# A change to a kernel

A Trainium2 kernel in raw Bass. Each change is traced through the code before it is run; then its result is given, and at the end why.

## The inputs

From the reference program:

~~~python
kernel_name = 'mk_vit_tower_d1_tok_img1024_r4_c116bf'
~~~

The reference program's inputs, by name, type and shape:

~~~text
x: float32 [64, 3, 64, 64]
L0_tok_W: float32 [256, 768]
L0_tok_b: float32 [256]
L0_tok_pos_emb: float32 [16, 256]
L0_attn_W_q: float32 [256, 256]
L0_attn_W_dkv: float32 [256, 64]
L0_attn_W_uk: float32 [64, 256]
L0_attn_W_uv: float32 [64, 256]
L0_attn_W_o: float32 [256, 256]
L0_attn_ln_gamma: float32 [64]
L0_attn_ln_beta: float32 [64]
L0_ffn_gate_w: float32 [8, 256]
L0_ffn_gate_bias: float32 [8]
L0_ffn_w1: float32 [8, 256, 256]
L0_ffn_w3: float32 [8, 256, 256]
L0_ffn_w2: float32 [8, 256, 256]
L0_ffn_sw1: float32 [512, 256]
L0_ffn_sw3: float32 [512, 256]
L0_ffn_sw2: float32 [256, 512]
~~~

## The kernel

This version passes the check below. Parts that the changes do not touch are left out, as marked.

~~~python
from contextlib import ExitStack
import numpy as np
import concourse.bass as bass
from concourse import mybir
F32 = mybir.dt.float32
I32 = mybir.dt.int32
ALU = mybir.AluOpType
ACT = mybir.ActivationFunctionType
AX = mybir.AxisListType
P = 128
IMAGES, CH, IMG, PS = 64, 3, 64, 16
NP = IMG // PS
T = NP * NP
D = 256
KD = D // P
FEAT = CH * PS * PS
KF = FEAT // P
HEADS, HD = 16, 16
HALF = 2
HPH = HEADS // HALF
LAT = 64
TOKENS = IMAGES * T
TILES = TOKENS // P
IPT = P // T
QG = 32
IPG = P // QG
GROUPS = IPT // IPG
E, INTER, TOPK = 8, 256, 2
KI = INTER // P
SINTER = 2 * INTER
KS = SINTER // P
SLOT_TILES = TOKENS * TOPK // P + E
EPS = 1e-5
RING = 4
BLOCKS = SLOT_TILES // RING
C_ID = 0
C_TRI = C_ID + P
C_ONE = C_TRI + P
C_CQ = C_ONE + P
C_SQ = C_CQ + HD
C_CK = C_SQ + HD
C_SK = C_CK + HD
C_CAUSAL = C_SK + HD
C_LT = C_CAUSAL + T
C_THR = C_LT + E * E
C_TILE = C_THR + E
C_MHALF = C_TILE + SLOT_TILES
C_HEAD = C_MHALF + 1
C_END = C_HEAD + HPH
R_POS = 0
R_B = R_POS + D
R_GAM = R_B + D
R_BET = R_GAM + LAT
R_BIAS = R_BET + LAT
R_END = R_BIAS + E
def bc(ap, n, at):
    pairs = [list(x) for x in ap.ap]
    shape = list(ap.shape)
    out = ap.unsqueeze(at)
    shape.insert(at, n)
    return out.broadcast_to(shape)
def later(i):
    return not isinstance(i, int) or i > 0
def build(nc, xp, w_emb, w_qd, w_kv, w_o, w_gs, w_s2, w_e13, w_e2, rows, consts, meta0, table0, out):
    ctx = ExitStack()
    with ctx:
        def sb(name, shape, dt=F32):
            return ctx.enter_context(nc.sbuf_tensor(name, shape, dt))
        def sem(name):
            return ctx.enter_context(nc.semaphore(name))
        bank = [ctx.enter_context(nc.psum_tensor(f"bank{i}", [P, 512], F32)) for i in range(8)]
        pj = [bank[0:2], bank[2:4]]
        at = [bank[4:6], bank[6:8]]
        xn_rows = nc.dram_tensor("xn_rows", (TOKENS, D), F32).ap()
        table = nc.dram_tensor("slot_table", (P * SLOT_TILES, 4), I32).ap()
        y_rows = nc.dram_tensor("y_rows", (TOKENS * TOPK + P * SLOT_TILES, D), F32).ap()
# ... lines 77 to 84 left out
        cst = sb("cst", [P, C_END])
        row = sb("row", [P, R_END])
        ident = cst[:, C_ID:C_ID + P]
        xt = [sb(f"xt{u}", [P, KF, P]) for u in (0, 1)]
        posb = sb("posb", [P, D])
        st = [sb(f"st{u}", [P, 40]) for u in (0, 1)]
        xn = [sb(f"xn{u}", [P, D]) for u in (0, 1)]
        xnT = [sb(f"xnT{u}", [P, KD * P]) for u in (0, 1)]
# ... lines 93 to 100 left out
        latT = [sb(f"latT{u}", [LAT, P]) for u in (0, 1)]
        qT = [sb(f"qT{u}", [P, HALF * P + QG - T]) for u in (0, 1)]
        pT = [sb(f"pT{u}", [P, GROUPS * HALF * P]) for u in (0, 1)]
        kx = [sb(f"kx{u}", [P, HALF * IPT, HPH, T]) for u in (0, 1)]
# ... lines 105 to 107 left out
        on = [sb(f"on{u}", [P, GROUPS * D]) for u in (0, 1)]
        sx = [sb(f"sx{u}", [P, 3, GROUPS * HEADS]) for u in (0, 1)]
        oT = [sb(f"oT{u}", [P, KD * P]) for u in (0, 1)]
        xn2 = [sb(f"xn2{u}", [P, D]) for u in (0, 1)]
        gxT = [sb(f"gxT{u}", [P, KD * P]) for u in (0, 1)]
        xn2T = sb("xn2T", [P, TILES, KD * P])
        acc = sb("acc", [P, TILES, D])
# ... lines 115 to 118 left out
        G = TILES * E
# ... lines 120 to 139 left out
        names = """ld_const ld_emb ld_qd ld_kv ld_o ld_s ld_e ld_init x_in0 x_in1 padded posb_ok
            emb h_ok h_stat h_aggr h_var h_rstd xn_ok xnT_ps xnT_ok qlat
            qc_ok qs_ok qr_ok l_stat l_aggr l_var l_rstd l_norm l_gam lat_ok latT_ps latT_ok qT_ps qT_ok
            k_ps kc_ok ks_ok kr_ok vT_ps vT_ok kT_ps kx_ok vx_ps vx_ok
            s_ps s_mask s_max s_sub s_exp s_sum s_rec pT_ps pT_ok pv_ps on_ok oT_ps oT_ok o_ps h2_ok
            h2_stat h2_aggr h2_var h2_rstd xn2_ok xn2T_ps xn2T_ok xn2T_kept xn2_out g_ps lg_ok
            sh_ps sh_tanh sh_gate sh_ok hsT_ps hsT_ok z_ps acc_ok
            route d_max d_exp cnt_ps routed scattered tab_in et_ok
            gat0 gat1 gat2 gat3 xgT_ps xgT_ok eh_ps e_tanh e_gate eh_ok ehT_ps ehT_ok y_ps y_ok
            sct0 sct1 sct2 sct3 yg0 yg1 yg2 yg3 f_add f_ok out_a out_b""".split()
        s = {n: sem(n) for n in names}
        x_in = (s["x_in0"], s["x_in1"])
        gat = [s[f"gat{r}"] for r in range(RING)]
        sct = [s[f"sct{r}"] for r in range(RING)]
        yg_in = [s[f"yg{r}"] for r in range(4)]
        PAIRS = TILES // 2
        steps_of = {"d": 0}
        block = ctx.enter_context(nc.Block())
        def heads(ap):
            return ap.rearrange("p (h j d) -> p h j d", h=HEADS, j=2)
        def by_head(ap):
            return ap.rearrange("p (h e) -> p h e", e=HD)
        @block.sync
        def _(sp):
            sp.dma_start(xt[0][:], xp[0]).then_inc(x_in[0], 16)
            sp.dma_start(cst[:], consts).then_inc(s["ld_const"], 16)
            sp.dma_start(row[:], rows).then_inc(s["ld_const"], 16)
            sp.dma_start(wqd[:], w_qd).then_inc(s["ld_qd"], 16)
            sp.dma_start(wkv[:], w_kv).then_inc(s["ld_kv"], 16)
            def patches(g, u):
                sp.wait_ge(s["emb"], g + 1)
                sp.dma_start(xt[u][:], xp[g + 2]).then_inc(x_in[u], 16)
            def rows_out(g, u):
                sp.wait_ge(s["xn2_ok"], g + 1)
                sp.dma_start(xn_rows[bass.ds(g * P, P), :], xn2[u][:]).then_inc(s["xn2_out"], 16)
            for u in (0, 1):
                patches(u, u)
            sp.dma_start(wo[:], w_o).then_inc(s["ld_o"], 16)
            sp.dma_start(wgs[:], w_gs).then_inc(s["ld_s"], 16)
            sp.dma_start(ws2[:], w_s2).then_inc(s["ld_s"], 16)
            sp.dma_start(table, table0).then_inc(s["ld_init"], 16)
            sp.dma_start(meta[:], meta0).then_inc(s["ld_init"], 16)
            for i in range(PAIRS):
                for u in (0, 1):
                    if i < PAIRS - 2:
                        patches(2 * i + 2 + u, u)
                for u in (0, 1):
                    rows_out(2 * i + u, u)
            sp.wait_ge(s["scattered"], 16 * TOPK * TILES)
            sp.dma_start(tb[:], table.rearrange("(p j) c -> p j c", p=P)).then_inc(s["tab_in"], 16)
            for r in range(RING):
                sp.wait_ge(sct[r], 16 * BLOCKS)
            y_tok = y_rows[0:TOKENS * TOPK, :].rearrange("(g p k) d -> p g k d", p=P, k=TOPK)
            for r in range(4):
                sp.dma_start(yg[r], y_tok[:, 2 * r:2 * r + 2]).then_inc(yg_in[r], 16)
            for g in range(0, TILES, 2):
                sp.wait_ge(s["f_ok"], g // 2 + 1)
                sp.dma_start(out[g * P:(g + 1) * P, :], acc[:, g, :]).then_inc(s["out_a"], 16)
            sp.wait_ge(s["out_a"], 16 * PAIRS)
            sp.wait_ge(s["out_b"], 16 * PAIRS)
        @block.gpsimd
        def _(pool):
            for u in (0, 1):
                nc.gpsimd.memset(qT[u][:, HALF * P:], 0.0).then_inc(s["padded"], 1)
            def rstd(u, g, src, tag):
                pool.wait_ge(s[tag + "_var"], g + 1)
                nc.gpsimd.tensor_tensor(st[u][:, src + 1:src + 2], st[u][:, src:src + 1], cst[:, C_MHALF:C_MHALF + 1],
                                        ALU.pow).then_inc(s[tag + "_rstd"], 1)
            def body(i, proj=True, attn=True):
                b = [2 * i, 2 * i + 1]
                a = [2 * i + 2, 2 * i + 3]
                if proj:
                    rstd(0, a[0], 8, "h")
                    rstd(1, a[1], 8, "h")
                    rstd(0, a[0], 20, "l")
                    rstd(1, a[1], 20, "l")
                if attn:
                    rstd(0, b[0], 32, "h2")
                    rstd(1, b[1], 32, "h2")
            pool.wait_ge(s["ld_const"], 32)
            body(-1, attn=False)
            body(0)
            with pool.Fori(1, PAIRS - 1) as i:
                body(i)
            body(PAIRS - 1, proj=False)
            pool.wait_ge(s["routed"], 1)
            pool.wait_ge(s["ld_init"], 32)
            for c in range(TOPK * TILES):
                nc.gpsimd.indirect_dma_start(
                    out=table, out_offset=bass.IndirectOffsetOnAxis(ap=ki[:, 3, c:c + 1], axis=0),
                    in_=meta[:, c, :], in_offset=None).then_inc(s["scattered"], 16)
            pool.wait_ge(s["tab_in"], 16)
            pool.wait_ge(s["xn2_out"], 16 * TILES)
            def gather(j):
                nc.gpsimd.indirect_dma_start(
                    out=xg[j % RING], out_offset=None, in_=xn_rows,
                    in_offset=bass.IndirectOffsetOnAxis(ap=tb[:, j, 0:1], axis=0)).then_inc(gat[j % RING], 16)
            def scatter(j):
                pool.wait_ge(s["y_ok"], j + 1)
                nc.gpsimd.indirect_dma_start(
                    out=y_rows, out_offset=bass.IndirectOffsetOnAxis(ap=tb[:, j, 1:2], axis=0),
# ... lines 241 to 251 left out
        def _(act):
            act.dma_start(wemb[:], w_emb).then_inc(s["ld_emb"], 16)
            act.dma_start(xt[1][:], xp[1]).then_inc(x_in[1], 16)
            def copy(dst, src, ready, at, done):
                act.wait_ge(s[ready], at)
                nc.scalar.copy(dst, src).then_inc(s[done], 1)
            def v_blocks(u, g):
                act.wait_ge(s["padded"], 2)
                act.wait_ge(s["vT_ps"], g + 1)
                for hd in range(HPH):
                    m = nc.scalar.activation(vxT[u][:, :, hd, :], pj[u][0][:, 0:D].rearrange("p (a k) -> p a k", k=T),
                                             ACT.Copy, scale=cst[:, C_HEAD + hd:C_HEAD + hd + 1])
                m.then_inc(s["vT_ok"], 1)
            def vx_round(u, g, r):
                copy(vx[u][:, 4 * r:4 * r + 4, :].rearrange("p a b -> p (a b)"), pj[u][1 - r % 2][:],
                     "vx_ps", 4 * g + r + 1, "vx_ok")
            def exp(u, g):
                act.wait_ge(s["s_sub"], g + 1)
                nc.scalar.activation(sc[u][:], sc[u][:], ACT.Exp).then_inc(s["s_exp"], 1)
            def pT_copy(u, g):
                copy(pT[u][:], at[u][1][:], "pT_ps", g + 1, "pT_ok")
            def oT_copy(u, g):
                copy(oT[u][:].rearrange("p (i q) -> p i q", q=T), at[u][1][:].rearrange("p (i q) -> p i q", q=QG)[:, :, 0:T],
                     "oT_ps", g + 1, "oT_ok")
            def body(i, proj=True, attn=True, extra=None):
                b = [2 * i, 2 * i + 1]
                a = [2 * i + 2, 2 * i + 3]
                if attn:
                    exp(0, b[0])
                if proj:
                    copy(xnT[0][:], pj[0][1][:, 0:D], "xnT_ps", a[0] + 1, "xnT_ok")
                if attn:
                    pT_copy(0, b[0])
                    exp(1, b[1])
                if proj:
                    copy(xnT[1][:], pj[1][1][:, 0:D], "xnT_ps", a[1] + 1, "xnT_ok")
                if attn:
                    pT_copy(1, b[1])
                if proj:
                    copy(latT[0][:], pj[0][1][0:LAT, 0:P], "latT_ps", a[0] + 1, "latT_ok")
                if attn:
                    oT_copy(0, b[0])
                if proj:
                    copy(latT[1][:], pj[1][1][0:LAT, 0:P], "latT_ps", a[1] + 1, "latT_ok")
                    v_blocks(0, a[0])
                if attn:
                    oT_copy(1, b[1])
                    copy(gxT[0][:], at[0][1][:, 0:D], "xn2T_ps", b[0] + 1, "xn2T_ok")
                    nc.scalar.copy(xn2T[:, b[0], :], at[0][1][:, 0:D]).then_inc(s["xn2T_kept"], 1)
                if proj:
                    copy(qT[0][:, 0:D], pj[0][1][:, 0:D], "qT_ps", a[0] + 1, "qT_ok")
                    v_blocks(1, a[1])
                    for r in range(4):
                        vx_round(0, a[0], r)
                if attn:
                    copy(gxT[1][:], at[1][1][:, 0:D], "xn2T_ps", b[1] + 1, "xn2T_ok")
                    nc.scalar.copy(xn2T[:, b[1], :], at[1][1][:, 0:D]).then_inc(s["xn2T_kept"], 1)
                if proj:
                    copy(qT[1][:, 0:D], pj[1][1][:, 0:D], "qT_ps", a[1] + 1, "qT_ok")
                    for r in range(4):
                        vx_round(1, a[1], r)
            body(-1, attn=False)
            for e in range(E):
                act.dma_start(we13[:, e, :], w_e13[e]).then_inc(s["ld_e"], 16)
                act.dma_start(we2[:, e, :], w_e2[e]).then_inc(s["ld_e"], 16)
            body(0)
            with act.Fori(1, PAIRS - 1) as i:
                body(i)
            body(PAIRS - 1, proj=False)
            def shared(g):
                u = g % 2
                act.wait_ge(s["sh_ps"], g + 1)
                nc.scalar.activation(th[u][:], bank[2 * u][:], ACT.Tanh, scale=0.5).then_inc(s["sh_tanh"], 1)
            def shared_T(g):
                copy(hsT[g % 2][:], bank[4 + g % 2][:], "hsT_ps", g + 1, "hsT_ok")
            act.wait_ge(s["d_max"], 1)
            nc.scalar.activation(rt[:, 0, :], rt[:, 0, :], ACT.Exp).then_inc(s["d_exp"], 1)
            shared(0)
# ... lines 330 to 367 left out
        def _(dve):
            dve.wait_ge(s["ld_const"], 32)
            nc.vector.tensor_tensor(posb[:], row[:, R_POS:R_POS + D], row[:, R_B:R_B + D], ALU.add).then_inc(s["posb_ok"], 1)
            def stats(u, g, src, col, ready, tag):
                dve.wait_ge(s["posb_ok"], 1)
                dve.wait_ge(s[ready], g + 1)
                nc.vector.bn_stats(st[u][:, col:col + 6], src).then_inc(s[tag + "_stat"], 1)
                dve.wait_ge(s["posb_ok"], 1)
                dve.wait_ge(s[tag + "_stat"], g + 1)
                nc.vector.bn_aggr(st[u][:, col + 6:col + 8], st[u][:, col:col + 6]).then_inc(s[tag + "_aggr"], 1)
                dve.wait_ge(s[tag + "_aggr"], g + 1)
                nc.vector.tensor_scalar(st[u][:, col + 8:col + 9], st[u][:, col + 7:col + 8], EPS, None,
                                        ALU.add).then_inc(s[tag + "_var"], 1)
            def normed(u, g, dst, src, col, tag, done):
                dve.wait_ge(s[tag + "_rstd"], g + 1)
                nc.vector.tensor_scalar(dst, src, st[u][:, col + 6:col + 7], st[u][:, col + 9:col + 10],
                                        ALU.subtract, ALU.mult).then_inc(s[done], 1)
            def embedded(u, g):
                dve.wait_ge(s["emb"], g + 1)
                nc.vector.tensor_tensor(acc[:, g, :], pj[u][0][:, 0:D], posb[:], ALU.add).then_inc(s["h_ok"], 1)
                stats(u, g, acc[:, g, :], 0, "h_ok", "h")
            def latent(u, g):
                normed(u, g, lat[u][:], pj[u][0][:, D:D + LAT], 12, "l", "l_norm")
                dve.wait_ge(s["l_norm"], g + 1)
                nc.vector.tensor_tensor(latg[u][:], lat[u][:], row[:, R_GAM:R_GAM + LAT], ALU.mult).then_inc(s["l_gam"], 1)
                dve.wait_ge(s["l_gam"], g + 1)
                nc.vector.tensor_tensor(lat[u][:], latg[u][:], row[:, R_BET:R_BET + LAT], ALU.add).then_inc(s["lat_ok"], 1)
            def rope(u, g, ps, c, sn, r, ccol, scol, tag):
                for dst, col, ok in ((c, ccol, tag + "c_ok"), (sn, scol, tag + "s_ok")):
                    nc.vector.tensor_tensor(dst[u][:].rearrange("p (h e) -> p h e", h=HEADS),
                                            ps.rearrange("p (h e) -> p h e", h=HEADS),
                                            bc(cst[:, col:col + HD], HEADS, 1), ALU.mult).then_inc(s[ok], 1)
                dve.wait_ge(s[tag + "s_ok"], g + 1)
                for j in (0, 1):
                    nc.vector.tensor_tensor(heads(r[u][:])[:, :, j, :], heads(c[u][:])[:, :, j, :],
                                            heads(sn[u][:])[:, :, 1 - j, :], ALU.add).then_inc(s[tag + "r_ok"], 1)
            def rope_q(u, g):
                rope(u, g, pj[u][0][:, 0:D], qc, qs, qr, C_CQ, C_SQ, "q")
            def rope_k(u, g):
                dve.wait_ge(s["k_ps"], g + 1)
                rope(u, g, pj[u][1][:, 0:D], kc, ks, kr, C_CK, C_SK, "k")
            def k_blocks(u, g):
                dve.wait_ge(s["kT_ps"], g + 1)
                for hf in range(HALF):
                    kT = pj[u][0][:, hf * P:(hf + 1) * P].rearrange("p (i k) -> p i k", k=T)
                    of = bc(bc(cst[:, C_HEAD:C_HEAD + HPH], T, 2), IPT, 1)
                    nc.vector.tensor_tensor(kx[u][:, hf * IPT:(hf + 1) * IPT], bc(kT, HPH, 2), of,
                                            ALU.mult).then_inc(s["kx_ok"], 1)
            def softmax1(u, g):
                sc3, mx = by_head(sc[u][:]), sx[u][:, 0, :]
                dve.wait_ge(s["s_ps"], g + 1)
                nc.vector.tensor_tensor(sc3, by_head(at[u][0][:]), bc(cst[:, C_CAUSAL:C_CAUSAL + T], GROUPS * HEADS, 1),
                                        ALU.add).then_inc(s["s_mask"], 1)
                dve.wait_ge(s["s_mask"], g + 1)
                nc.vector.tensor_reduce(mx, sc3, AX.X, ALU.max).then_inc(s["s_max"], 1)
                dve.wait_ge(s["s_max"], g + 1)
                nc.vector.tensor_tensor(sc3, sc3, bc(mx, T, 2), ALU.subtract).then_inc(s["s_sub"], 1)
            def softmax2(u, g):
                dve.wait_ge(s["s_exp"], g + 1)
                nc.vector.tensor_reduce(sx[u][:, 1, :], by_head(sc[u][:]), AX.X, ALU.add).then_inc(s["s_sum"], 1)
                dve.wait_ge(s["s_sum"], g + 1)
                nc.vector.reciprocal(sx[u][:, 2, :], sx[u][:, 1, :]).then_inc(s["s_rec"], 1)
            def attended(u, g):
                dve.wait_ge(s["s_rec"], g + 1)
                dve.wait_ge(s["pv_ps"], g + 1)
                nc.vector.tensor_tensor(by_head(on[u][:]), by_head(at[u][0][:]), bc(sx[u][:, 2, :], HD, 2), ALU.mult)\
                    .then_inc(s["on_ok"], 1)
            def residual(u, g):
                dve.wait_ge(s["o_ps"], g + 1)
                nc.vector.tensor_tensor(acc[:, g, :], at[u][0][:, 0:D], acc[:, g, :], ALU.add).then_inc(s["h2_ok"], 1)
                stats(u, g, acc[:, g, :], 24, "h2_ok", "h2")
            def norm2(u, g, i):
                if later(i):
                    dve.wait_ge(s["xn2_out"], 32 * i)
                normed(u, g, xn2[u][:], acc[:, g, :], 24, "h2", "xn2_ok")
            def logits(u, g):
                dve.wait_ge(s["g_ps"], g + 1)
                nc.vector.tensor_copy(lg[:, g, :], at[u][0][:, 0:E]).then_inc(s["lg_ok"], 1)
            def body(i, proj=True, attn=True):
                b = [2 * i, 2 * i + 1]
                a = [2 * i + 2, 2 * i + 3]
                if proj:
                    embedded(0, a[0])
                if attn:
                    softmax1(0, b[0])
                if proj:
                    normed(0, a[0], xn[0][:], acc[:, a[0], :], 0, "h", "xn_ok")
                    embedded(1, a[1])
                if attn:
                    softmax2(0, b[0])
                    softmax1(1, b[1])
                if proj:
                    normed(1, a[1], xn[1][:], acc[:, a[1], :], 0, "h", "xn_ok")
                    stats(0, a[0], pj[0][0][:, D:D + LAT], 12, "qlat", "l")
                if attn:
                    softmax2(1, b[1])
                if proj:
                    latent(0, a[0])
                if attn:
                    attended(0, b[0])
                if proj:
                    stats(1, a[1], pj[1][0][:, D:D + LAT], 12, "qlat", "l")
                    rope_q(0, a[0])
                    latent(1, a[1])
                if attn:
                    attended(1, b[1])
                    residual(0, b[0])
                if proj:
                    rope_k(0, a[0])
                if attn:
                    norm2(0, b[0], i)
                if proj:
                    rope_q(1, a[1])
                if attn:
                    residual(1, b[1])
                if proj:
                    rope_k(1, a[1])
                if attn:
                    norm2(1, b[1], i)
                if proj:
                    k_blocks(0, a[0])
                if attn:
                    logits(0, b[0])
                if proj:
                    k_blocks(1, a[1])
                if attn:
                    logits(1, b[1])
            dve.wait_ge(s["posb_ok"], 1)
            body(-1, attn=False)
            body(0)
            with dve.Fori(1, PAIRS - 1) as i:
                body(i)
            body(PAIRS - 1, proj=False)
            def shared(g):
                u = g % 2
                dve.wait_ge(s["sh_tanh"], g + 1)
                nc.vector.scalar_tensor_tensor(hs[u][:], th[u][:], 1.0, bank[2 * u][:], ALU.add, ALU.mult).then_inc(s["sh_gate"], 1)
                dve.wait_ge(s["sh_gate"], g + 1)
                nc.vector.scalar_tensor_tensor(hs[u][:], hs[u][:], 0.5, bank[2 * u + 1][:], ALU.mult, ALU.mult).then_inc(s["sh_ok"], 1)
            def shared_add(g):
                dve.wait_ge(s["z_ps"], g + 1)
# ... lines 509 to 514 left out
            def e3(ap):
                return ap.rearrange("p (g e) -> p g e", e=E)
# ... lines 517 to 605 left out
        def _(pe):
            def product(dst, pairs):
                for n, (a, b) in enumerate(pairs):
                    m = nc.tensor.matmul(dst, a, b, start=n == 0, stop=n == len(pairs) - 1)
                return m
            def transposed(dst, src, blocks, done):
                for b in range(blocks):
                    m = nc.tensor.transpose(dst[:, b * P:(b + 1) * P], src[:, b * P:(b + 1) * P], ident)
                m.then_inc(s[done], 1)
            def blocks_of(t, n):
                return [t[:, k * P:(k + 1) * P] for k in range(n)]
            def embed(u, g, i):
                pe.wait_ge(x_in[u], 16 * (i + 2))
                if later(i + 1):
                    pe.wait_ge(s["vx_ok"], 8 * i + 8)
                product(pj[u][0][:, 0:D], [(xt[u][:, k, :], wemb[:, k, :]) for k in range(KF)]).then_inc(s["emb"], 1)
            def xn_t(u, g):
                pe.wait_ge(s["xn_ok"], g + 1)
                transposed(pj[u][1], xn[u], KD, "xnT_ps")
            def q_latent(u, g):
                pe.wait_ge(s["xnT_ok"], g + 1)
                product(pj[u][0][:, 0:D + LAT], list(zip(blocks_of(xnT[u], KD), [wqd[:, k, :] for k in range(KD)])))\
                    .then_inc(s["qlat"], 1)
            def latent_t(u, g):
                pe.wait_ge(s["padded"], 2)
                pe.wait_ge(s["lat_ok"], g + 1)
                nc.tensor.transpose(pj[u][1][0:LAT, 0:P], lat[u][:], ident).then_inc(s["latT_ps"], 1)
            def keys(u, g):
                pe.wait_ge(s["latT_ok"], g + 1)
                product(pj[u][1][:, 0:D], [(latT[u][:], wkv[:, 0:D])]).then_inc(s["k_ps"], 1)
            def values_t(u, g):
                pe.wait_ge(s["qs_ok"], g + 1)
                for hf in range(HALF):
                    m = product(pj[u][0][:, hf * P:(hf + 1) * P], [(wkv[:, D + hf * P:D + (hf + 1) * P], latT[u][:])])
                m.then_inc(s["vT_ps"], 1)
            def q_t(u, g):
                pe.wait_ge(s["qr_ok"], 2 * (g + 1))
                pe.wait_ge(s["ks_ok"], g + 1)
                transposed(pj[u][1], qr[u], HALF, "qT_ps")
            def k_t(u, g):
                pe.wait_ge(s["kr_ok"], 2 * (g + 1))
                pe.wait_ge(s["vT_ok"], g + 1)
                transposed(pj[u][0], kr[u], HALF, "kT_ps")
            def values(u, g):
                for r in range(4):
                    if r == 0:
                        pe.wait_ge(s["qT_ok"], g + 1)
                    elif r == 1:
                        pe.wait_ge(s["kx_ok"], 2 * (g + 1))
                    else:
                        pe.wait_ge(s["vx_ok"], 4 * g + r - 1)
                    for q in range(4):
                        m = nc.tensor.transpose(pj[u][1 - r % 2][:, q * P:(q + 1) * P],
                                                vxT[u][:, 4 * r + q].rearrange("p h k -> p (h k)"), ident)
                    m.then_inc(s["vx_ps"], 1)
            def by_image(b, queries, blocks):
                for hf in range(HALF):
                    for gr in range(GROUPS):
                        c = (hf * GROUPS + gr) * P
                        for n in range(IPG):
                            im = gr * IPG + n
                            m = nc.tensor.matmul(b[n * QG:(n + 1) * QG, c:c + P], queries(hf, im), blocks(hf * IPT + im),
                                                 start=True, stop=True, tile_position=(0, n * QG))
                return m
            def scores(u, g, i):
                pe.wait_ge(s["kx_ok"], 2 * (g + 1))
                pe.wait_ge(s["qT_ok"], g + 1)
                if later(i):
                    pe.wait_ge(s["lg_ok"], 2 * i)
                by_image(at[u][0], lambda hf, im: qT[u][:, hf * P + im * T:hf * P + im * T + QG],
                         lambda n: kx[u][:, n].rearrange("p h k -> p (h k)")).then_inc(s["s_ps"], 1)
            def exps_t(u, g):
                pe.wait_ge(s["s_exp"], g + 1)
                transposed(at[u][1], sc[u], GROUPS * HALF, "pT_ps")
            def attend(u, g):
                pe.wait_ge(s["pT_ok"], g + 1)
                pe.wait_ge(s["vx_ok"], 4 * g + 4)
                by_image(at[u][0], lambda hf, im: pT[u][:, hf * GROUPS * P + im * QG:hf * GROUPS * P + (im + 1) * QG],
                         lambda n: vx[u][:, n, :]).then_inc(s["pv_ps"], 1)
            def attended_t(u, g):
                pe.wait_ge(s["on_ok"], g + 1)
                transposed(at[u][1], on[u], GROUPS * HALF, "oT_ps")
            def o_proj(u, g):
                pe.wait_ge(s["oT_ok"], g + 1)
                product(at[u][0][:, 0:D], list(zip(blocks_of(oT[u], KD), [wo[:, k, :] for k in range(KD)]))).then_inc(s["o_ps"], 1)
            def xn2_t(u, g):
                pe.wait_ge(s["xn2_ok"], g + 1)
                transposed(at[u][1], xn2[u], KD, "xn2T_ps")
            def gate(u, g):
                pe.wait_ge(s["xn2T_ok"], g + 1)
                product(at[u][0][:, 0:P], list(zip(blocks_of(gxT[u], KD), [wgs[:, k, 0:P] for k in range(KD)]))).then_inc(s["g_ps"], 1)
            def body(i, proj=True, attn=True):
                b = [2 * i, 2 * i + 1]
                a = [2 * i + 2, 2 * i + 3]
                if attn:
                    scores(0, b[0], i)
                if proj:
                    embed(0, a[0], i)
                if attn:
                    scores(1, b[1], i)
                if proj:
                    embed(1, a[1], i)
                    xn_t(0, a[0])
                if attn:
                    exps_t(0, b[0])
                if proj:
                    q_latent(0, a[0])
                    xn_t(1, a[1])
                if attn:
                    attend(0, b[0])
                    exps_t(1, b[1])
                if proj:
                    q_latent(1, a[1])
                    latent_t(0, a[0])
                if attn:
                    attend(1, b[1])
                    attended_t(0, b[0])
                if proj:
                    keys(0, a[0])
                    latent_t(1, a[1])
                    values_t(0, a[0])
                if attn:
                    o_proj(0, b[0])
                    attended_t(1, b[1])
                if proj:
                    keys(1, a[1])
                if attn:
                    o_proj(1, b[1])
                    xn2_t(0, b[0])
                if proj:
                    q_t(0, a[0])
                    values_t(1, a[1])
                    k_t(0, a[0])
                if attn:
                    gate(0, b[0])
                if proj:
                    q_t(1, a[1])
                    values(0, a[0])
                if attn:
                    xn2_t(1, b[1])
                if proj:
                    k_t(1, a[1])
                if attn:
                    gate(1, b[1])
                if proj:
                    values(1, a[1])
            pe.wait_ge(s["ld_const"], 32)
            pe.wait_ge(s["ld_emb"], 16)
            pe.wait_ge(s["ld_qd"], 16)
            pe.wait_ge(s["ld_kv"], 16)
            body(-1, attn=False)
            pe.wait_ge(s["ld_o"], 16)
            pe.wait_ge(s["ld_s"], 32)
            body(0)
            with pe.Fori(1, PAIRS - 1) as i:
                body(i)
            body(PAIRS - 1, proj=False)
            def shared_up(g):
                u = g % 2
                if g >= 2:
                    pe.wait_ge(s["sh_ok"], g - 1)
                for n in (0, 1):
                    m = product(bank[2 * u + n][:], [(xn2T[:, g, k * P:(k + 1) * P], wgs[:, k, E + n * SINTER:E + (n + 1) * SINTER])
                                                     for k in range(KD)])
                m.then_inc(s["sh_ps"], 1)
# ... lines 771 to 856 left out
    scale = 1.0 / np.sqrt(HD)
# ... lines 858 to 874 left out
def kernel(x, L0_tok_W, L0_tok_b, L0_tok_pos_emb, L0_attn_W_q, L0_attn_W_dkv, L0_attn_W_uk, L0_attn_W_uv, L0_attn_W_o,
# ... lines 876 to 880 left out
    def blocks(w, k):
        w = a(w)
        return np.ascontiguousarray(w.reshape(k, P, -1).transpose(1, 0, 2).reshape(P, -1))
    def spread(v):
        return np.broadcast_to(a(v)[None, :], (P, a(v).shape[0]))
    xs = a(x).reshape(TILES, IPT, CH, NP, PS, NP, PS).transpose(0, 2, 4, 6, 1, 3, 5).reshape(TILES, KF, P, P)
    c, meta, table = constants()
    ins = {
# ... lines 889 to 897 left out
        "rows": np.ascontiguousarray(np.concatenate(
            [np.tile(a(L0_tok_pos_emb), (IPT, 1)), spread(L0_tok_b), spread(L0_attn_ln_gamma), spread(L0_attn_ln_beta),
# ... lines 900 to 903 left out
    args = [nc.dram_tensor(n, v.shape, mybir.dt.from_np(v.dtype), kind="ExternalInput").ap() for n, v in ins.items()]
    args.append(nc.dram_tensor("out", (TOKENS, D), F32, kind="ExternalOutput").ap())
# ... lines 906 to 909 left out
~~~

## The check

Each version is built for the chip and then run in the instruction-level simulator with its race detector on. The run must end, and the outputs must be finite and agree with the reference within bounds. A version can fail by a data race, a semaphore race, a deadlock, NaN or inf, wrong values, a read of memory that it has not written, or a refusal by the build. The simulator fills memory that was never written with NaN and refuses most reads of bytes that still belong to an earlier tile.

## Change 1, to the kernel above

~~~diff
--- before.py
+++ after.py
@@ -59,8 +59,23 @@
     out = ap.unsqueeze(at)
     shape.insert(at, n)
     return out.broadcast_to(shape)
-def later(i):
-    return not isinstance(i, int) or i > 0
+def tile(i, c):
+    return 2 * i + c, c % 2, i + c // 2
+def exists(g):
+    return not isinstance(g, int) or 0 <= g < TILES
+def later(n):
+    return not isinstance(n, int) or n > 0
+def stages(i, c):
+    return {name: tile(i, c + ahead) for name, ahead in (("project", 3), ("spread", 2), ("attend", 1), ("close", 0))
+            if exists(tile(i, c + ahead)[0])}
+def slots(engine, slot):
+    for c in range(-3, 1):
+        slot(0, c)
+    with engine.Fori(0, TILES // 2 - 2) as i:
+        slot(i, 1)
+        slot(i, 2)
+    for c in range(TILES - 3, TILES):
+        slot(0, c)
 def build(nc, xp, w_emb, w_qd, w_kv, w_o, w_gs, w_s2, w_e13, w_e2, rows, consts, meta0, table0, out):
     ctx = ExitStack()
     with ctx:
@@ -142,7 +157,7 @@
             qc_ok qs_ok qr_ok l_stat l_aggr l_var l_rstd l_norm l_gam lat_ok latT_ps latT_ok qT_ps qT_ok
             k_ps kc_ok ks_ok kr_ok vT_ps vT_ok kT_ps kx_ok vx_ps vx_ok
             s_ps s_mask s_max s_sub s_exp s_sum s_rec pT_ps pT_ok pv_ps on_ok oT_ps oT_ok o_ps h2_ok
-            h2_stat h2_aggr h2_var h2_rstd xn2_ok xn2T_ps xn2T_ok xn2T_kept xn2_out g_ps lg_ok
+            h2_stat h2_aggr h2_var h2_rstd xn2_ok xn2T_ps xn2T_ok xn2T_kept xn2_free g_ps lg_ok
             sh_ps sh_tanh sh_gate sh_ok hsT_ps hsT_ok z_ps acc_ok
             route d_max d_exp cnt_ps routed scattered tab_in et_ok
             gat0 gat1 gat2 gat3 xgT_ps xgT_ok eh_ps e_tanh e_gate eh_ok ehT_ps ehT_ok y_ps y_ok
@@ -166,25 +181,21 @@
             sp.dma_start(row[:], rows).then_inc(s["ld_const"], 16)
             sp.dma_start(wqd[:], w_qd).then_inc(s["ld_qd"], 16)
             sp.dma_start(wkv[:], w_kv).then_inc(s["ld_kv"], 16)
-            def patches(g, u):
-                sp.wait_ge(s["emb"], g + 1)
-                sp.dma_start(xt[u][:], xp[g + 2]).then_inc(x_in[u], 16)
-            def rows_out(g, u):
-                sp.wait_ge(s["xn2_ok"], g + 1)
-                sp.dma_start(xn_rows[bass.ds(g * P, P), :], xn2[u][:]).then_inc(s["xn2_out"], 16)
-            for u in (0, 1):
-                patches(u, u)
+            def patches(g):
+                sp.wait_ge(s["emb"], g - 1)
+                sp.dma_start(xt[g % 2][:], xp[g]).then_inc(x_in[g % 2], 16)
+            patches(2)
+            patches(3)
             sp.dma_start(wo[:], w_o).then_inc(s["ld_o"], 16)
             sp.dma_start(wgs[:], w_gs).then_inc(s["ld_s"], 16)
             sp.dma_start(ws2[:], w_s2).then_inc(s["ld_s"], 16)
             sp.dma_start(table, table0).then_inc(s["ld_init"], 16)
             sp.dma_start(meta[:], meta0).then_inc(s["ld_init"], 16)
-            for i in range(PAIRS):
-                for u in (0, 1):
-                    if i < PAIRS - 2:
-                        patches(2 * i + 2 + u, u)
-                for u in (0, 1):
-                    rows_out(2 * i + u, u)
+            for g in range(TILES):
+                if g + 4 < TILES:
+                    patches(g + 4)
+                sp.wait_ge(s["xn2_ok"], g + 1)
+                sp.dma_start(xn_rows[g * P:(g + 1) * P, :], xn2[g % 2][:]).then_inc(s["xn2_free"], 16)
             sp.wait_ge(s["scattered"], 16 * TOPK * TILES)
             sp.dma_start(tb[:], table.rearrange("(p j) c -> p j c", p=P)).then_inc(s["tab_in"], 16)
             for r in range(RING):
@@ -201,27 +212,22 @@
         def _(pool):
             for u in (0, 1):
                 nc.gpsimd.memset(qT[u][:, HALF * P:], 0.0).then_inc(s["padded"], 1)
+            nc.gpsimd.memset(xn2[0][:, 0:1], 0.0).then_inc(s["xn2_free"], 32)
             def rstd(u, g, src, tag):
                 pool.wait_ge(s[tag + "_var"], g + 1)
                 nc.gpsimd.tensor_tensor(st[u][:, src + 1:src + 2], st[u][:, src:src + 1], cst[:, C_MHALF:C_MHALF + 1],
                                         ALU.pow).then_inc(s[tag + "_rstd"], 1)
-            def body(i, proj=True, attn=True):
-                b = [2 * i, 2 * i + 1]
-                a = [2 * i + 2, 2 * i + 3]
-                if proj:
-                    rstd(0, a[0], 8, "h")
-                    rstd(1, a[1], 8, "h")
-                    rstd(0, a[0], 20, "l")
-                    rstd(1, a[1], 20, "l")
-                if attn:
-                    rstd(0, b[0], 32, "h2")
-                    rstd(1, b[1], 32, "h2")
+            def slot(i, c):
+                now = stages(i, c)
+                if "close" in now:
+                    g, u, _ = now["close"]
+                    rstd(u, g, 32, "h2")
+                if "project" in now:
+                    g, u, _ = now["project"]
+                    rstd(u, g, 8, "h")
+                    rstd(u, g, 20, "l")
             pool.wait_ge(s["ld_const"], 32)
-            body(-1, attn=False)
-            body(0)
-            with pool.Fori(1, PAIRS - 1) as i:
-                body(i)
-            body(PAIRS - 1, proj=False)
+            slots(pool, slot)
             pool.wait_ge(s["routed"], 1)
             pool.wait_ge(s["ld_init"], 32)
             for c in range(TOPK * TILES):
@@ -229,7 +235,7 @@
                     out=table, out_offset=bass.IndirectOffsetOnAxis(ap=ki[:, 3, c:c + 1], axis=0),
                     in_=meta[:, c, :], in_offset=None).then_inc(s["scattered"], 16)
             pool.wait_ge(s["tab_in"], 16)
-            pool.wait_ge(s["xn2_out"], 16 * TILES)
+            pool.wait_ge(s["xn2_free"], 32 + 16 * TILES)
             def gather(j):
                 nc.gpsimd.indirect_dma_start(
                     out=xg[j % RING], out_offset=None, in_=xn_rows,
@@ -262,6 +268,12 @@
                     m = nc.scalar.activation(vxT[u][:, :, hd, :], pj[u][0][:, 0:D].rearrange("p (a k) -> p a k", k=T),
                                              ACT.Copy, scale=cst[:, C_HEAD + hd:C_HEAD + hd + 1])
                 m.then_inc(s["vT_ok"], 1)
+            def k_blocks(u, g):
+                act.wait_ge(s["kT_ps"], g + 1)
+                for hd in range(HPH):
+                    m = nc.scalar.activation(kx[u][:, :, hd, :], pj[u][0][:, 0:D].rearrange("p (a k) -> p a k", k=T),
+                                             ACT.Copy, scale=cst[:, C_HEAD + hd:C_HEAD + hd + 1])
+                m.then_inc(s["kx_ok"], 1)
             def vx_round(u, g, r):
                 copy(vx[u][:, 4 * r:4 * r + 4, :].rearrange("p a b -> p (a b)"), pj[u][1 - r % 2][:],
                      "vx_ps", 4 * g + r + 1, "vx_ok")
@@ -273,51 +285,40 @@
             def oT_copy(u, g):
                 copy(oT[u][:].rearrange("p (i q) -> p i q", q=T), at[u][1][:].rearrange("p (i q) -> p i q", q=QG)[:, :, 0:T],
                      "oT_ps", g + 1, "oT_ok")
-            def body(i, proj=True, attn=True, extra=None):
-                b = [2 * i, 2 * i + 1]
-                a = [2 * i + 2, 2 * i + 3]
-                if attn:
-                    exp(0, b[0])
-                if proj:
-                    copy(xnT[0][:], pj[0][1][:, 0:D], "xnT_ps", a[0] + 1, "xnT_ok")
-                if attn:
-                    pT_copy(0, b[0])
-                    exp(1, b[1])
-                if proj:
-                    copy(xnT[1][:], pj[1][1][:, 0:D], "xnT_ps", a[1] + 1, "xnT_ok")
-                if attn:
-                    pT_copy(1, b[1])
-                if proj:
-                    copy(latT[0][:], pj[0][1][0:LAT, 0:P], "latT_ps", a[0] + 1, "latT_ok")
-                if attn:
-                    oT_copy(0, b[0])
-                if proj:
-                    copy(latT[1][:], pj[1][1][0:LAT, 0:P], "latT_ps", a[1] + 1, "latT_ok")
-                    v_blocks(0, a[0])
-                if attn:
-                    oT_copy(1, b[1])
-                    copy(gxT[0][:], at[0][1][:, 0:D], "xn2T_ps", b[0] + 1, "xn2T_ok")
-                    nc.scalar.copy(xn2T[:, b[0], :], at[0][1][:, 0:D]).then_inc(s["xn2T_kept"], 1)
-                if proj:
-                    copy(qT[0][:, 0:D], pj[0][1][:, 0:D], "qT_ps", a[0] + 1, "qT_ok")
-                    v_blocks(1, a[1])
-                    for r in range(4):
-                        vx_round(0, a[0], r)
-                if attn:
-                    copy(gxT[1][:], at[1][1][:, 0:D], "xn2T_ps", b[1] + 1, "xn2T_ok")
-                    nc.scalar.copy(xn2T[:, b[1], :], at[1][1][:, 0:D]).then_inc(s["xn2T_kept"], 1)
-                if proj:
-                    copy(qT[1][:, 0:D], pj[1][1][:, 0:D], "qT_ps", a[1] + 1, "qT_ok")
-                    for r in range(4):
-                        vx_round(1, a[1], r)
-            body(-1, attn=False)
+            def slot(i, c):
+                now = stages(i, c)
+                if "close" in now:
+                    o, uo, _ = now["close"]
+                    oT_copy(uo, o)
+                if "spread" in now:
+                    k, uk, _ = now["spread"]
+                    v_blocks(uk, k)
+                if "attend" in now:
+                    q, uq, _ = now["attend"]
+                    exp(uq, q)
+                if "spread" in now:
+                    copy(qT[uk][:, 0:D], pj[uk][1][:, 0:D], "qT_ps", k + 1, "qT_ok")
+                if "attend" in now:
+                    pT_copy(uq, q)
+                if "spread" in now:
+                    k_blocks(uk, k)
+                if "project" in now:
+                    a, ua, _ = now["project"]
+                    copy(xnT[ua][:], pj[ua][1][:, 0:D], "xnT_ps", a + 1, "xnT_ok")
+                if "spread" in now:
+                    vx_round(uk, k, 0)
+                if "close" in now:
+                    copy(gxT[uo][:], at[uo][1][:, 0:D], "xn2T_ps", o + 1, "xn2T_ok")
+                    nc.scalar.copy(xn2T[:, o, :], at[uo][1][:, 0:D]).then_inc(s["xn2T_kept"], 1)
+                if "spread" in now:
+                    for r in range(1, 4):
+                        vx_round(uk, k, r)
+                if "project" in now:
+                    copy(latT[ua][:], pj[ua][1][0:LAT, 0:P], "latT_ps", a + 1, "latT_ok")
             for e in range(E):
                 act.dma_start(we13[:, e, :], w_e13[e]).then_inc(s["ld_e"], 16)
                 act.dma_start(we2[:, e, :], w_e2[e]).then_inc(s["ld_e"], 16)
-            body(0)
-            with act.Fori(1, PAIRS - 1) as i:
-                body(i)
-            body(PAIRS - 1, proj=False)
+            slots(act, slot)
             def shared(g):
                 u = g % 2
                 act.wait_ge(s["sh_ps"], g + 1)
@@ -406,13 +407,6 @@
             def rope_k(u, g):
                 dve.wait_ge(s["k_ps"], g + 1)
                 rope(u, g, pj[u][1][:, 0:D], kc, ks, kr, C_CK, C_SK, "k")
-            def k_blocks(u, g):
-                dve.wait_ge(s["kT_ps"], g + 1)
-                for hf in range(HALF):
-                    kT = pj[u][0][:, hf * P:(hf + 1) * P].rearrange("p (i k) -> p i k", k=T)
-                    of = bc(bc(cst[:, C_HEAD:C_HEAD + HPH], T, 2), IPT, 1)
-                    nc.vector.tensor_tensor(kx[u][:, hf * IPT:(hf + 1) * IPT], bc(kT, HPH, 2), of,
-                                            ALU.mult).then_inc(s["kx_ok"], 1)
             def softmax1(u, g):
                 sc3, mx = by_head(sc[u][:]), sx[u][:, 0, :]
                 dve.wait_ge(s["s_ps"], g + 1)
@@ -436,68 +430,41 @@
                 dve.wait_ge(s["o_ps"], g + 1)
                 nc.vector.tensor_tensor(acc[:, g, :], at[u][0][:, 0:D], acc[:, g, :], ALU.add).then_inc(s["h2_ok"], 1)
                 stats(u, g, acc[:, g, :], 24, "h2_ok", "h2")
-            def norm2(u, g, i):
-                if later(i):
-                    dve.wait_ge(s["xn2_out"], 32 * i)
+            def norm2(u, g):
+                dve.wait_ge(s["xn2_free"], 16 * (g + 1))
                 normed(u, g, xn2[u][:], acc[:, g, :], 24, "h2", "xn2_ok")
             def logits(u, g):
                 dve.wait_ge(s["g_ps"], g + 1)
                 nc.vector.tensor_copy(lg[:, g, :], at[u][0][:, 0:E]).then_inc(s["lg_ok"], 1)
-            def body(i, proj=True, attn=True):
-                b = [2 * i, 2 * i + 1]
-                a = [2 * i + 2, 2 * i + 3]
-                if proj:
-                    embedded(0, a[0])
-                if attn:
-                    softmax1(0, b[0])
-                if proj:
-                    normed(0, a[0], xn[0][:], acc[:, a[0], :], 0, "h", "xn_ok")
-                    embedded(1, a[1])
-                if attn:
-                    softmax2(0, b[0])
-                    softmax1(1, b[1])
-                if proj:
-                    normed(1, a[1], xn[1][:], acc[:, a[1], :], 0, "h", "xn_ok")
-                    stats(0, a[0], pj[0][0][:, D:D + LAT], 12, "qlat", "l")
-                if attn:
-                    softmax2(1, b[1])
-                if proj:
-                    latent(0, a[0])
-                if attn:
-                    attended(0, b[0])
-                if proj:
-                    stats(1, a[1], pj[1][0][:, D:D + LAT], 12, "qlat", "l")
-                    rope_q(0, a[0])
-                    latent(1, a[1])
-                if attn:
-                    attended(1, b[1])
-                    residual(0, b[0])
-                if proj:
-                    rope_k(0, a[0])
-                if attn:
-                    norm2(0, b[0], i)
-                if proj:
-                    rope_q(1, a[1])
-                if attn:
-                    residual(1, b[1])
-                if proj:
-                    rope_k(1, a[1])
-                if attn:
-                    norm2(1, b[1], i)
-                if proj:
-                    k_blocks(0, a[0])
-                if attn:
-                    logits(0, b[0])
-                if proj:
-                    k_blocks(1, a[1])
-                if attn:
-                    logits(1, b[1])
+            def slot(i, c):
+                now = stages(i, c)
+                if "close" in now:
+                    o, uo, _ = now["close"]
+                    attended(uo, o)
+                if "spread" in now:
+                    k, uk, _ = now["spread"]
+                    rope_k(uk, k)
+                if "attend" in now:
+                    q, uq, _ = now["attend"]
+                    softmax1(uq, q)
+                if "close" in now:
+                    residual(uo, o)
+                if "project" in now:
+                    a, ua, _ = now["project"]
+                    embedded(ua, a)
+                if "close" in now:
+                    norm2(uo, o)
+                if "attend" in now:
+                    softmax2(uq, q)
+                if "project" in now:
+                    normed(ua, a, xn[ua][:], acc[:, a, :], 0, "h", "xn_ok")
+                    stats(ua, a, pj[ua][0][:, D:D + LAT], 12, "qlat", "l")
+                    rope_q(ua, a)
+                    latent(ua, a)
+                if "close" in now:
+                    logits(uo, o)
             dve.wait_ge(s["posb_ok"], 1)
-            body(-1, attn=False)
-            body(0)
-            with dve.Fori(1, PAIRS - 1) as i:
-                body(i)
-            body(PAIRS - 1, proj=False)
+            slots(dve, slot)
             def shared(g):
                 u = g % 2
                 dve.wait_ge(s["sh_tanh"], g + 1)
@@ -614,10 +581,10 @@
                 m.then_inc(s[done], 1)
             def blocks_of(t, n):
                 return [t[:, k * P:(k + 1) * P] for k in range(n)]
-            def embed(u, g, i):
-                pe.wait_ge(x_in[u], 16 * (i + 2))
-                if later(i + 1):
-                    pe.wait_ge(s["vx_ok"], 8 * i + 8)
+            def embed(u, g, n):
+                pe.wait_ge(x_in[u], 16 * (n + 1))
+                if later(n):
+                    pe.wait_ge(s["vx_ok"], 4 * (g - 1))
                 product(pj[u][0][:, 0:D], [(xt[u][:, k, :], wemb[:, k, :]) for k in range(KF)]).then_inc(s["emb"], 1)
             def xn_t(u, g):
                 pe.wait_ge(s["xn_ok"], g + 1)
@@ -646,12 +613,12 @@
                 pe.wait_ge(s["kr_ok"], 2 * (g + 1))
                 pe.wait_ge(s["vT_ok"], g + 1)
                 transposed(pj[u][0], kr[u], HALF, "kT_ps")
-            def values(u, g):
-                for r in range(4):
+            def values(u, g, rounds):
+                for r in rounds:
                     if r == 0:
                         pe.wait_ge(s["qT_ok"], g + 1)
                     elif r == 1:
-                        pe.wait_ge(s["kx_ok"], 2 * (g + 1))
+                        pe.wait_ge(s["kx_ok"], g + 1)
                     else:
                         pe.wait_ge(s["vx_ok"], 4 * g + r - 1)
                     for q in range(4):
@@ -667,11 +634,11 @@
                             m = nc.tensor.matmul(b[n * QG:(n + 1) * QG, c:c + P], queries(hf, im), blocks(hf * IPT + im),
                                                  start=True, stop=True, tile_position=(0, n * QG))
                 return m
-            def scores(u, g, i):
-                pe.wait_ge(s["kx_ok"], 2 * (g + 1))
+            def scores(u, g, n):
+                pe.wait_ge(s["kx_ok"], g + 1)
                 pe.wait_ge(s["qT_ok"], g + 1)
-                if later(i):
-                    pe.wait_ge(s["lg_ok"], 2 * i)
+                if later(n):
+                    pe.wait_ge(s["lg_ok"], g - 1)
                 by_image(at[u][0], lambda hf, im: qT[u][:, hf * P + im * T:hf * P + im * T + QG],
                          lambda n: kx[u][:, n].rearrange("p h k -> p (h k)")).then_inc(s["s_ps"], 1)
             def exps_t(u, g):
@@ -694,72 +661,55 @@
             def gate(u, g):
                 pe.wait_ge(s["xn2T_ok"], g + 1)
                 product(at[u][0][:, 0:P], list(zip(blocks_of(gxT[u], KD), [wgs[:, k, 0:P] for k in range(KD)]))).then_inc(s["g_ps"], 1)
-            def body(i, proj=True, attn=True):
-                b = [2 * i, 2 * i + 1]
-                a = [2 * i + 2, 2 * i + 3]
-                if attn:
-                    scores(0, b[0], i)
-                if proj:
-                    embed(0, a[0], i)
-                if attn:
-                    scores(1, b[1], i)
-                if proj:
-                    embed(1, a[1], i)
-                    xn_t(0, a[0])
-                if attn:
-                    exps_t(0, b[0])
-                if proj:
-                    q_latent(0, a[0])
-                    xn_t(1, a[1])
-                if attn:
-                    attend(0, b[0])
-                    exps_t(1, b[1])
-                if proj:
-                    q_latent(1, a[1])
-                    latent_t(0, a[0])
-                if attn:
-                    attend(1, b[1])
-                    attended_t(0, b[0])
-                if proj:
-                    keys(0, a[0])
-                    latent_t(1, a[1])
-                    values_t(0, a[0])
-                if attn:
-                    o_proj(0, b[0])
-                    attended_t(1, b[1])
-                if proj:
-                    keys(1, a[1])
-                if attn:
-                    o_proj(1, b[1])
-                    xn2_t(0, b[0])
-                if proj:
-                    q_t(0, a[0])
-                    values_t(1, a[1])
-                    k_t(0, a[0])
-                if attn:
-                    gate(0, b[0])
-                if proj:
-                    q_t(1, a[1])
-                    values(0, a[0])
-                if attn:
-                    xn2_t(1, b[1])
-                if proj:
-                    k_t(1, a[1])
-                if attn:
-                    gate(1, b[1])
-                if proj:
-                    values(1, a[1])
+            def slot(i, c):
+                now = stages(i, c)
+                if "attend" in now:
+                    q, uq, nq = now["attend"]
+                    scores(uq, q, nq)
+                if "spread" in now:
+                    k, uk, _ = now["spread"]
+                    keys(uk, k)
+                if "close" in now:
+                    o, uo, _ = now["close"]
+                    attended_t(uo, o)
+                if "spread" in now:
+                    values_t(uk, k)
+                if "project" in now:
+                    a, ua, na = now["project"]
+                    embed(ua, a, na)
+                if "close" in now:
+                    o_proj(uo, o)
+                if "spread" in now:
+                    q_t(uk, k)
+                if "attend" in now:
+                    exps_t(uq, q)
+                if "spread" in now:
+                    k_t(uk, k)
+                    values(uk, k, (0,))
+                if "project" in now:
+                    xn_t(ua, a)
+                if "attend" in now:
+                    attend(uq, q)
+                if "close" in now:
+                    xn2_t(uo, o)
+                if "project" in now:
+                    q_latent(ua, a)
+                if "spread" in now:
+                    values(uk, k, (1, 2))
+                if "close" in now:
+                    gate(uo, o)
+                if "spread" in now:
+                    values(uk, k, (3,))
+                if "project" in now:
+                    latent_t(ua, a)
+                if c == -2:
+                    pe.wait_ge(s["ld_o"], 16)
+                    pe.wait_ge(s["ld_s"], 32)
             pe.wait_ge(s["ld_const"], 32)
             pe.wait_ge(s["ld_emb"], 16)
             pe.wait_ge(s["ld_qd"], 16)
             pe.wait_ge(s["ld_kv"], 16)
-            body(-1, attn=False)
-            pe.wait_ge(s["ld_o"], 16)
-            pe.wait_ge(s["ld_s"], 32)
-            body(0)
-            with pe.Fori(1, PAIRS - 1) as i:
-                body(i)
-            body(PAIRS - 1, proj=False)
+            slots(pe, slot)
             def shared_up(g):
                 u = g % 2
                 if g >= 2:
~~~

### Trace

1. Diff in order, with TILES = 64·16/128 = 8.
 - Helpers: `tile`, `exists`, `stages` and `slots` replace the pair loop with one tile per slot and four stages, at offsets 3, 2, 1 and 0.
 - Semaphores: `xn2_out` becomes `xn2_free`.
 - SP: `patches(g)` is re-indexed, and the row stores to `xn_rows` increment `xn2_free` by 16.
 - Pool: a memset of `xn2[0][:, 0:1]` adds 32 to `xn2_free`; `rstd` is reordered; the final wait is `32 + 16 * TILES`.
 - ACT: `k_blocks` moves here, giving one `kx_ok` per tile; the copies are reordered; the expert weight loads move ahead of all slots.
 - DVE: `k_blocks` is removed; `norm2` waits `xn2_free >= 16 * (g + 1)`; the order is new.
 - PE: waits are recounted for `embed`, `scores` and `values`; `values` is split into rounds; the order is new.

2. Slot walk. `slots` runs c = -3..0 with i = 0, then `Fori(0, 2)` with c = 1, 2, then c = 5, 6, 7. The closing tiles are 0, then 1, 2, 3, 4, then 5, 6, 7. Projects are tile 0 at c=-3 up to tile 3 at c=0, then 4, 5, 6, 7 in the loop; `exists` drops tile 8 at c=5. Every tile meets every stage once. In the loop u = c % 2 is right because 2*i is even.

3. Input counts. `embed` waits `x_in[u] >= 16 * (n + 1)` with n = i + c//2. Tile 4 is tile(0, 4), so n = 2 and the wait is 48, the third load into `xt[0]`. `patches(g)` waits `emb >= g - 1`, the embed of tile g-2, so at most one load per `x_in` semaphore is outstanding beyond the consumed ones. The count is sound.

4. Do the projection banks clash? `embed` waits `vx_ok >= 4 * (g - 1)`, which is all four rounds of tiles 0..g-2, the last users of `pj[u]`. `k_t` waits `kr_ok` and `vT_ok`; `values` round 1 waits `kx_ok >= g + 1`, now incremented once on the last of eight ACT copies. ACT is strict FIFO, so the last increment covers the earlier seven. Rounds 2 and 3 wait `vx_ok >= 4g+1` and `4g+2`. These bank reuses are ordered.

5. Is the moved `k_blocks` legal and of the same shape? `kx[u][:, :, hd, :]` is [128, 16, 16]; the source is `pj[u][0][:, 0:D]` as (16, 16). The scale is the `C_HEAD` column, the same factor as before, and the same form as `v_blocks`. ACT may read PSUM. The earlier readers of `kx[u]`, `scores` of tile k-2, precede `k_t` of tile k on PE, whose `kT_ps` gates the write. No fault there.

6. Attention banks. `scores` waits `lg_ok >= g - 1`, logits of tile g-2, which closed in the previous slot. The second copy out of `at[uo][1]` (`xn2T_kept`) precedes `exp` of the next tile of that parity on ACT, and `exps_t` waits for `s_exp`. That closes `at[u][1]`.

7. Deadlock question, full slot. PE order: scores, keys, attended_t, values_t, embed, o_proj, q_t, exps_t, k_t, values 0, xn_t, attend, xn2_t, q_latent, values 1–2, gate, values 3, latent_t. ACT: oT, v_blocks, exp, qT, pT, k_blocks, xnT, vx0, gxT, vx1–3, latT. DVE: attended, rope_k, softmax1, residual, embedded, norm2, softmax2, normed, stats, rope_q, latent, logits. `attended` uses `pv_ps` of the slot before; `exps_t` needs `exp`, which needs softmax1, which needs only scores; `xn_t` needs `normed`, behind softmax2; `gate` needs gxT, behind vx0, behind values 0. Each dependency points backwards in these orders. Pool takes h2 before h, the order in which DVE produces `h2_var` and `h_var`.

8. Start-up. At c == -2, PE waits `ld_o` and `ld_s`; SP issues those after `patches(3)`, which needs `emb >= 2`, and tile 1's embed precedes that wait in the same slot. No cycle arises.

9. `xn2_free`, first trips. Before the memset the value is 0, and `norm2(0)` waits 16, `norm2(1)` waits 32. A store needs `xn2_ok`, hence `norm2(0)`, hence the memset. So those first waits can be opened only by the memset's 32, and the memset's write into `xn2[0]` precedes the DVE write.

10. `norm2(2)` waits 48, meant as 32 plus the store of tile 0, whose source `xn2[0]` is about to be overwritten. Which stores can be in flight then? `norm2(1)` waited for 32, already met by the memset, so it does not wait for store 0. Its `xn2_ok` = 2 lets SP issue store 1. Between the two stores SP has only `patches(5)` with `wait_ge(s["emb"], 4)` and `wait_ge(s["xn2_ok"], 2)`; neither waits for store 0 to complete.

11. So stores 0 and 1 both add to `xn2_free` with no order, and either can lift it from 32 to 48. Does the SP queue order them? The Trainium skill's DMA page says completion is not FIFO per issuing engine, and that two DMAs in flight on one semaphore can let a wait pass before the first has fully landed, since their engine completions mix; it asks for one semaphore per in-flight slot. So 48 may come from store 1, or from shares of both, while store 0 still reads `xn2[0]`.

12. Does another chain force store 0 to finish before `norm2(2)`? DVE's other waits there, `h2_rstd` and the rest, come from compute; none follows a store's completion. No other line waits for it before Pool's final `32 + 16 * TILES`. It stays open.

13. The former wait compared: `32 * i` in `norm2(0, 2i)` demanded every store yet issued, since tile 2i had no `xn2_ok` yet; `norm2(1, ...)` reused a value already reached. That all-issued property is what the new per-tile threshold drops. A middle trip repeats it: `norm2(4)` waits 80, with stores 2 and 3 possibly both outstanding.

14. The memset's increment of 32 from Pool is unusual; the skill's general rule has compute semaphores increment by 1. Nothing printed shows the builder refusing the larger amount, so this is a smaller risk to the build.

15. Weighing: orders, banks and counts elsewhere close. The defect is the wait on `xn2_free` at `norm2(2)`, which different unordered increments can meet; the possible overwrite of `xn2[0]` under store 0 is its consequence. The forecast is a semaphore race first, with a data race on `xn2` as the next likeliest report.

Verdict before the run: it fails with a semaphore race (chance of passing: 9 in 100).

### Result

The version failed with a semaphore race.

~~~text
SemaphoreRace: DVE (I-1345) waits for semaphore $169 xn2_free >= 96, which can be met by SP (I-81) (incremented it to 96) and also by SP (I-83) (incremented it to 112): on hardware the wait may pass after either.
~~~

## Trying a fix

Steps 10 to 13 found this fault. DVE's wait for 96 is `norm2(5)`, meant for store 3 (SP's increment to 96), which store 4 (to 112) can also meet. Each parity of `xn2` needs its own semaphore, in both primers, stores, waits and Pool's final wait.

~~~diff
--- before.py
+++ after.py
@@ -158,5 +158,5 @@
             k_ps kc_ok ks_ok kr_ok vT_ps vT_ok kT_ps kx_ok vx_ps vx_ok
             s_ps s_mask s_max s_sub s_exp s_sum s_rec pT_ps pT_ok pv_ps on_ok oT_ps oT_ok o_ps h2_ok
-            h2_stat h2_aggr h2_var h2_rstd xn2_ok xn2T_ps xn2T_ok xn2T_kept xn2_free g_ps lg_ok
+            h2_stat h2_aggr h2_var h2_rstd xn2_ok xn2T_ps xn2T_ok xn2T_kept xn2_free0 xn2_free1 g_ps lg_ok
             sh_ps sh_tanh sh_gate sh_ok hsT_ps hsT_ok z_ps acc_ok
             route d_max d_exp cnt_ps routed scattered tab_in et_ok
@@ -165,4 +165,5 @@
         s = {n: sem(n) for n in names}
         x_in = (s["x_in0"], s["x_in1"])
+        xn2_free = (s["xn2_free0"], s["xn2_free1"])
         gat = [s[f"gat{r}"] for r in range(RING)]
         sct = [s[f"sct{r}"] for r in range(RING)]
@@ -196,5 +197,5 @@
                     patches(g + 4)
                 sp.wait_ge(s["xn2_ok"], g + 1)
-                sp.dma_start(xn_rows[g * P:(g + 1) * P, :], xn2[g % 2][:]).then_inc(s["xn2_free"], 16)
+                sp.dma_start(xn_rows[g * P:(g + 1) * P, :], xn2[g % 2][:]).then_inc(xn2_free[g % 2], 16)
             sp.wait_ge(s["scattered"], 16 * TOPK * TILES)
             sp.dma_start(tb[:], table.rearrange("(p j) c -> p j c", p=P)).then_inc(s["tab_in"], 16)
@@ -213,5 +214,6 @@
             for u in (0, 1):
                 nc.gpsimd.memset(qT[u][:, HALF * P:], 0.0).then_inc(s["padded"], 1)
-            nc.gpsimd.memset(xn2[0][:, 0:1], 0.0).then_inc(s["xn2_free"], 32)
+            for u in (0, 1):
+                nc.gpsimd.memset(xn2[u][:, 0:1], 0.0).then_inc(xn2_free[u], 16)
             def rstd(u, g, src, tag):
                 pool.wait_ge(s[tag + "_var"], g + 1)
@@ -236,5 +238,6 @@
                     in_=meta[:, c, :], in_offset=None).then_inc(s["scattered"], 16)
             pool.wait_ge(s["tab_in"], 16)
-            pool.wait_ge(s["xn2_free"], 32 + 16 * TILES)
+            for u in (0, 1):
+                pool.wait_ge(xn2_free[u], 16 + 16 * PAIRS)
             def gather(j):
                 nc.gpsimd.indirect_dma_start(
@@ -431,6 +434,6 @@
                 nc.vector.tensor_tensor(acc[:, g, :], at[u][0][:, 0:D], acc[:, g, :], ALU.add).then_inc(s["h2_ok"], 1)
                 stats(u, g, acc[:, g, :], 24, "h2_ok", "h2")
-            def norm2(u, g):
-                dve.wait_ge(s["xn2_free"], 16 * (g + 1))
+            def norm2(u, g, n):
+                dve.wait_ge(xn2_free[u], 16 * (n + 1))
                 normed(u, g, xn2[u][:], acc[:, g, :], 24, "h2", "xn2_ok")
             def logits(u, g):
@@ -440,5 +443,5 @@
                 now = stages(i, c)
                 if "close" in now:
-                    o, uo, _ = now["close"]
+                    o, uo, no = now["close"]
                     attended(uo, o)
                 if "spread" in now:
@@ -454,5 +457,5 @@
                     embedded(ua, a)
                 if "close" in now:
-                    norm2(uo, o)
+                    norm2(uo, o, no)
                 if "attend" in now:
                     softmax2(uq, q)
~~~

On each semaphore the primer gives 16 and the store of tile g-2 brings it to the 16·(n+1) that `norm2(g)` awaits. The next increment is the store of tile g, which follows that wait through `xn2_ok`. Four stores per parity end at 80, Pool's final count. The risks are one more semaphore, the primers' increments of 16, and a fault after tile 5 that the first report hid. The recount of the other waits makes passing likely. Chance of passing: 86 in 100.

The patched version passed the check.

The run confirms that the split passes the check; it was not run on a chip. The patch cures the fault: `norm2(g)` waits for the store of tile g-2 alone, so no needed overlap is given up. The forecast's "the store of tile g-2 brings it to the 16·(n+1)" is false for tiles 0 and 1, whose wait for 16 the primer alone meets. "Steps 10 to 13 found this fault" holds for the mechanism only: those steps place it at `norm2(2)` and `norm2(4)`, which another chain orders, as told below. No hunk was tested alone. The printed lines show no other place to mend.

## Why change 1 failed

The rule is in the Trainium skill's DMA page: completion is not FIFO per issuing engine, and DMAs in flight need one semaphore per slot. An equal increment beyond the count races when it is ordered neither after the wait nor after the increments that the wait counted, and no other chain shows the counted ones complete.

Before the change, `32 * i` for tile 2i covered all stores issued so far.

The result on a chip could be wrong (not run): DVE may overwrite `xn2[1]` under store 3.

The trace in hindsight. The forecast was right. Step 11 named the mechanism, and step 13 the lost protection. But step 12 missed a chain, so its "It stays open" is false for `norm2(2)`. SP issues `patches(5)` after store 0. In the slot of `norm2(2)`, `embedded` of tile 5 comes first on DVE and waits for `emb`, behind PE's wait on `x_in[1]` for that load. Within one ring a later packet's write comes after an earlier packet's read, and the skill's DMA page says that a semaphore increment lands only after every earlier write from its DMA engine. So, with both DMAs spread over the same 16 rings, as the skill gives for 128 partitions (the view `xp` is in left-out lines), store 0 is over before `norm2(2)`. The overwrite in step 11 and the case of `norm2(4)` in step 13 fall in the same way, the latter by `patches(7)` after store 2. `patches(7)` is the last load and is issued before store 3, so `norm2(5)` is the first wait without such a chain. That fits the report, though the message does not name the chain. Step 14's doubt, an increment of 32 on a memset, is settled for the builder and simulator only: the build went through. Step 7's no-deadlock finding is borne out by the patched version, which leaves those orders alone and passed.

To carry over. When a per-pair wait on a shared DMA semaphore becomes a per-tile threshold, check whether a later store on that semaphore can already be in flight at the wait. If nothing orders its increment after the wait or after the increments that the wait counts, and no other chain shows the counted stores complete, the count does not identify which buffer is free.
